# A change to a kernel

A Trainium2 kernel in raw Bass. Each change is traced through the code before it is run; then its result is given, and at the end why.

## The inputs

From the reference program:

~~~python
kernel_name = 'mk_gnn_preln_d2_gnn_r32_1fde11'
~~~

The reference program's inputs, by name, type and shape:

~~~text
x: float32 [50000, 128]
src: int32 [25000]
dst: int32 [25000]
edge_type_4: int32 [25000]
node_type_3: int32 [50000]
L0_gnn_Wk: float32 [3, 128, 128]
L0_gnn_bk: float32 [3, 128]
L0_gnn_Wq: float32 [3, 128, 128]
L0_gnn_bq: float32 [3, 128]
L0_gnn_Wv: float32 [3, 128, 128]
L0_gnn_bv: float32 [3, 128]
L0_gnn_Wa: float32 [3, 128, 128]
L0_gnn_ba: float32 [3, 128]
L0_gnn_rel_pri: float32 [4, 8]
L0_gnn_rel_att: float32 [4, 8, 16, 16]
L0_gnn_rel_msg: float32 [4, 8, 16, 16]
L0_gnn_skip: float32 [3]
L0_gnn_ln_g: float32 [3, 128]
L0_gnn_ln_b: float32 [3, 128]
L1_gnn_W1: float32 [128, 128]
L1_gnn_b1: float32 [128]
L1_gnn_W2: float32 [128, 128]
L1_gnn_b2: float32 [128]
~~~

## The kernel

This version passes the check below. Parts that the changes do not touch are left out, as marked.

~~~python
from contextlib import ExitStack
import concourse.bass as bass
from concourse import mybir
F32 = mybir.dt.float32
BF16 = mybir.dt.bfloat16
FP16 = mybir.dt.float16
I32 = mybir.dt.int32
ALU = mybir.AluOpType
ACT = mybir.ActivationFunctionType
AX = mybir.AxisListType
P = 128
D = 128
N = 50000
E = 25000
TYPES = 3
RELS = 4
HEADS = 8
DK = D // HEADS
ET = -(-E // P)
EP = ET * P
HALF = ET // 2
U = 4
EG = ET // U
NT = -(-N // P)
NP = NT * P
# ... lines 26 to 35 stand in the diff
NW = 131
C_RA, C_NA, C_SO, C_SI, C_IDX, C_RSTD, C_NMR, C_TYPE = 128, 129, 130, 131, 132, 133, 134, 135
NJ = 4
NGR = -(-NT // NJ)
SKIP = 100000
RESET = -1.0e38
NB = 14
NC = ET // NB
BH = NB * HEADS
BC = NC * P
HW = 2 * (NB - 1) * HEADS + HEADS
EPS = 1e-5
SPLIT = 3
K9 = TYPES * SPLIT
CW = 129
# ... lines 51 to 56 stand in the diff
                       rel_msg, skip, ln_g, ln_b, W1, b1, W2, b2, out):
    top = ExitStack()
    with top, nc.allow_non_contiguous_dma(reason="small parameter and index lists"):
        def dram(name, shape, dt):
            return nc.dram_tensor(name, shape, dt, kind="Internal").ap()
        xt = dram("xt", [NP, RW], F32)
        xd_rows = dram("xd_rows", [EP, NW], F32)
# ... lines 64 to 70 stand in the diff
        keep_row = dram("keep_row", [EP], BF16)
        dst_pad = dram("dst_pad", [EP + P], I32)
        src_pad = dram("src_pad", [EP + P], I32)
        et_pad = dram("et_pad", [EP + P], I32)
        type_pad = dram("type_pad", [NP], I32)
        def sb_in(ctx):
            return lambda name, shape, dt: ctx.enter_context(nc.sbuf_tensor(name, shape, dt))
        def ps_in(ctx):
            return lambda name, shape, dt: ctx.enter_context(nc.psum_tensor(name, shape, dt))
        def sem_in(ctx):
            return lambda name: ctx.enter_context(nc.semaphore(name))
        def phase_sems(prefix=""):
            held = []
            def take(name):
                held.append(nc.alloc_semaphore(prefix + name))
                return held[-1]
            def clear():
                nc.all_engine_barrier()
                nc.clear_and_free_semaphores(held)
                nc.all_engine_barrier()
            return take, clear
        sb, sem = sb_in(top), sem_in(top)
# ... lines 93 to 96 left out
        kk9 = sb("kk9", [P, K9], F32)
        typ9 = sb("typ9", [K9, 1], F32)
        a3 = sb("a3", [P, TYPES], F32)
# ... lines 100 to 120 left out
        def aggregate(st, tmp, mean, var, link):
            nc.vector.tensor_tensor(tmp[:, 0], st[:, :, 1], st[:, :, 4], ALU.add)
            nc.vector.tensor_tensor(tmp[:, 1], st[:, :, 1], st[:, :, 4], ALU.subtract)
            link(nc.vector.tensor_tensor(tmp[:, 2], st[:, :, 2], st[:, :, 5], ALU.add))
            nc.vector.tensor_scalar(mean, tmp[:, 0], 0.5, None, ALU.mult)
            nc.vector.tensor_scalar(tmp[:, 2], tmp[:, 2], 1.0 / D, EPS, ALU.mult, ALU.add)
            link(nc.vector.scalar_tensor_tensor(tmp[:, 1], tmp[:, 1], 0.25, tmp[:, 1], ALU.mult, ALU.mult))
            return nc.vector.tensor_tensor(var, tmp[:, 1], tmp[:, 2], ALU.add)
        turn = {}
        def settle(eng, name):
            if name not in turn:
                turn[name] = sem(f"turn_{name}")
            eng.sem_inc(turn[name], 1)
        def sort_edges():
            with ExitStack() as ctx:
                lb = sb_in(ctx)
                ls, clear = phase_sems("sort_")
# ... lines 138 to 151 left out
                with nc.Block() as block:
                    @block.sync
                    def _(sp):
                        sp.dma_start(all_i[:], dst_pad[1:1 + P].partition_broadcast(P)).then_inc(row_in, 16)
                        with sp.Fori(1, ET) as t:
                            sp.wait_ge(row_set, t)
                            settle(sp, "sp")
                            sp.dma_start(all_i[:], dst_pad[bass.ds(t * P + 1, P)].partition_broadcast(P)).then_inc(row_in, 16)
                    @block.scalar
                    def _(act):
                        for k, pad in enumerate((dst_pad, src_pad, et_pad)):
                            act.dma_start(col_i[:, k], pad[1:1 + EP].rearrange("(t p) -> p t", p=P)).then_inc(cols_in, 16)
                    @block.tensor
                    def _(pe):
                        pe.wait_ge(cols_in, 48)
                        pe.nop()
                    @block.gpsimd
                    def _(pool):
                        pool.memset(earlier[:], 1.0).then_inc(tri, 1)
                        pool.wait_ge(tri, 1)
                        pool.affine_select(out=earlier[:], in_=earlier[:], compare_op=ALU.is_ge, fill=0.0, base=-1,
                                           pattern=[[-1, P]], channel_multiplier=1).then_inc(tri, 1)
                        with pool.Fori(0, ET) as t:
                            pool.wait_ge(ready, t + 1)
                            settle(pool, "pool")
                            for k, pad in enumerate((dst_pad, src_pad, et_pad)):
                                pool.indirect_dma_start(out=pad.rearrange("(n o) -> n o", o=1),
                                                        out_offset=bass.IndirectOffsetOnAxis(ap=place[:], axis=0),
                                                        in_=moved[:, k:k + 1], in_offset=None).then_inc(sent, 16)
                        pool.wait_ge(sent, 48 * ET)
                    @block.vector
                    def _(dve):
                        with dve.Fori(0, ET) as t:
                            dve.wait_ge(row_in, t * 16 + 16)
                            dve.tensor_scalar(all_f[:, bass.ds(t * P, P)], all_i[:], 0.5, None, ALU.add).then_inc(row_set, 1)
# ... lines 187 to 190 left out
                        def tile(t, first):
                            n = [0]
                            def link(ins):
                                n[0] += 1
                                ins.then_inc(step_v, 1)
                                dve.wait_ge(step_v, t * K + n[0])
# ... lines 197 to 205 left out
                            dve.sem_inc(ready, 1)
# ... lines 207 to 212 left out
        with ExitStack() as ctx:
            lb, lp = sb_in(ctx), ps_in(ctx)
            ls, clear = phase_sems("list_")
# ... lines 216 to 227 left out
            with nc.Block() as block:
                @block.sync
                def _(sp):
                    for pad, given in ((dst_pad, dst), (src_pad, src), (et_pad, edge_type)):
                        sp.dma_start(pad[1:1 + E].rearrange("(a b) -> a b", b=25),
                                     given.rearrange("(a b) -> a b", b=25)).then_inc(padded, 16)
                    sp.wait_ge(pads_set, 3)
                    for pad, k in ((dst_pad, 0), (src_pad, 0), (et_pad, 1)):
                        sp.dma_start(pad[0:1].rearrange("(o b) -> o b", o=1), pad_i[:, 1, 0:1]).then_inc(padded, 16)
                        sp.dma_start(pad[1 + E:EP + 3].rearrange("(o b) -> o b", o=1),
                                     pad_i[:, k, 0:EP + 2 - E]).then_inc(padded, 16)
                    sp.dma_start(type_pad[0:N].rearrange("(a b) -> a b", b=50),
                                 node_type.rearrange("(a b) -> a b", b=50)).then_inc(padded, 16)
                    sp.dma_start(type_pad[N:NP].rearrange("(o b) -> o b", o=1), pad_i[:, 1, 1:1 + NP - N]).then_inc(padded, 16)
                    sp.wait_ge(padded, 16 * 11)
                    for k in range(2):
                        sp.dma_start(pair_i[:, k], dst_pad[1 + k:1 + k + EP].rearrange("(p t) -> p t", p=P)).then_inc(pairs_in, 16)
                @block.gpsimd
                def _(pool):
                    pool.memset(pad_i[:, 0], N).then_inc(pads_set, 1)
                    pool.memset(pad_i[:, 1, 0:1], -1).then_inc(pads_set, 1)
                    pool.memset(pad_i[:, 1, 1:P], 0).then_inc(pads_set, 1)
                @block.vector
                def _(dve):
                    dve.memset(ones[:], 1.0).then_inc(falls_step, 1)
                    dve.wait_ge(pairs_in, 32)
                    dve.tensor_copy(pair_f[:], pair_i[:]).then_inc(falls_step, 1)
                    dve.wait_ge(falls_step, 2)
                    dve.tensor_tensor(falls[:], pair_f[:, 0], pair_f[:, 1], ALU.is_gt).then_inc(falls_step, 1)
                    dve.wait_ge(falls_step, 3)
                    dve.reduce_sum(falls_p[:], falls[:], AX.X).then_inc(falls_step, 1)
                    dve.wait_ge(summed, 1)
                    dve.tensor_copy(count[:], total[:]).then_inc(falls_step, 1)
                    dve.wait_ge(falls_step, 5)
                @block.tensor
                def _(pe):
                    pe.wait_ge(falls_step, 4)
                    nc.tensor.matmul(total[:], falls_p[:], ones[:], start=True, stop=True).then_inc(summed, 1)
# ... lines 266 to 269 left out
        with ExitStack() as ctx:
            lb, lp = sb_in(ctx), ps_in(ctx)
            ls, clear = phase_sems()
            rows = lb("rows", [HALF, 5, 2, P], I32)
# ... lines 274 to 279 left out
            ty_hot = lb("ty_hot", [P, TYPES, LO], BF16)
# ... lines 281 to 286 left out
            rowk = lb("rowk", [K9, 4], F32)
            rowk_i = lb("rowk_i", [K9, 1], I32)
            hot_hi = lb("hot_hi", [P, U, 2, P], BF16)
            hot_lo = lb("hot_lo", [P, U, 2, LO], BF16)
            deg = lb("deg", [P, 2, LO], F32)
            node_f = lb("node_f", [P, LO], F32)
            node_i = lb("node_i", [P, LO], I32)
            cum = lb("cum", [P, LO], F32)
            has = lb("has", [P, LO], F32)
            zero = lb("zero", [P, LO], F32)
            power = lb("power", [P, 2, LO], F32)
            at3 = lb("at3", [P, 3, LO], F32)
            upper = lb("upper", [P, P], F32)
            pri = lb("pri", [P, RELS], F32)
            bias_f = lb("bias_f", [SPLIT, TYPES * 3 * D], F32)
            bias_r = lb("bias_r", [SPLIT, TYPES * 3 * D], F32)
            bias_p = lb("bias_p", [SPLIT, SPLIT, TYPES * 3 * D], BF16)
            tab_f = lb("tab_f", [K9, CW + GW], F32)
            tab_r = lb("tab_r", [K9, CW + GW], F32)
            tab_p = lb("tab_p", [K9, SPLIT, CW + GW], BF16)
# ... lines 307 to 312 stand in the diff
            weights_in = ls("weights_in")
            rel_zero = ls("rel_zero")
            pool_c = ls("pool_c")
            vec = ls("vec")
# ... lines 317 to 322 left out
            tot_ready = ls("tot_ready")
            offs_ready = ls("offs_ready")
            powed = ls("powed")
            deg_ready = ls("deg_ready")
# ... lines 327 to 338 stand in the diff
                        sp.dma_start(rel_row[c * HALF:(c + 1) * HALF], rel_flag[:, :, c]).then_inc(stored, 16)
# ... lines 340 to 349 stand in the diff
                        act.dma_start(w_kv[:, t, 0], Wk[t]).then_inc(weights_in, 16)
                        act.dma_start(w_kv[:, t, 1], Wv[t]).then_inc(weights_in, 16)
                        act.dma_start(w_q[:, t], Wq[t]).then_inc(weights_in, 16)
                        act.dma_start(w_a[:, t], Wa[t]).then_inc(weights_in, 16)
# ... lines 354 to 357 left out
                    act.dma_start(a3[:], skip.partition_broadcast(P)).then_inc(sk_in, 16)
                    for t in range(TYPES):
                        r9 = slice(SPLIT * t, SPLIT * t + SPLIT)
                        act.dma_start(sk9[r9], skip[t:t + 1].partition_broadcast(SPLIT)).then_inc(sk_in, 16)
                        act.dma_start(tab_f[r9, 0:D], ba[t].partition_broadcast(SPLIT)).then_inc(weights_in, 16)
                        act.dma_start(tab_f[r9, CW:CW + D], ln_g[t].partition_broadcast(SPLIT)).then_inc(weights_in, 16)
                        act.dma_start(tab_f[r9, CW + D:CW + GW], ln_b[t].partition_broadcast(SPLIT)).then_inc(weights_in, 16)
                        at = 2 * D * t
                        act.dma_start(bias_f[:, at:at + D], bk[t].partition_broadcast(SPLIT)).then_inc(weights_in, 16)
                        act.dma_start(bias_f[:, at + D:at + 2 * D], bv[t].partition_broadcast(SPLIT)).then_inc(weights_in, 16)
                        at = 2 * D * TYPES + D * t
                        act.dma_start(bias_f[:, at:at + D], bq[t].partition_broadcast(SPLIT)).then_inc(weights_in, 16)
# ... lines 370 to 373 left out
                        act.dma_start(rel_v[hs, :, hs], rel_msg[:, h].rearrange("r d f -> d r f")).then_inc(weights_in, 16)
                        act.dma_start(pri[hs, :], rel_pri[:, h].partition_broadcast(DK)).then_inc(weights_in, 16)
                    act.wait_ge(sk_in, 16 * 4)
                    nc.scalar.activation(a3[:], a3[:], ACT.Exp, scale=-1.0).then_inc(exps, 1)
# ... lines 378 to 383 stand in the diff
                    pool.memset(rel_v[:], 0.0).then_inc(rel_zero, 1)
                    pool.memset(ident[:], 0.0).then_inc(pool_c, 1)
                    pool.memset(identb[:], 0.0).then_inc(pool_c, 1)
                    pool.memset(upper[:], 1.0).then_inc(pool_c, 1)
# ... lines 388 to 391 left out
                    pool.affine_select(out=upper[:], in_=upper[:], compare_op=ALU.is_ge, fill=0.0, base=-1,
                                       pattern=[[1, P]], channel_multiplier=-1).then_inc(pool_c, 1)
                    pool.iota(iota_i[:], [[1, LO]], base=0, channel_multiplier=0).then_inc(pool_c, 1)
# ... lines 395 to 400 stand in the diff
                    def link(ins):
                        n[0] += 1
                        ins.then_inc(vec, 1)
                        dve.wait_ge(vec, n[0])
                    dve.memset(zero[:], 0.0).then_inc(vec, 1)
                    dve.memset(ones3[:], 1.0).then_inc(vec, 1)
                    n[0] = 2
                    dve.wait_ge(pool_c, 10)
                    dve.tensor_copy(iota_h[:], iota_i[:]).then_inc(vec, 1)
                    dve.tensor_copy(iota3[:], iota_i[:, 0:4]).then_inc(vec, 1)
                    dve.tensor_copy(kk9[:], kk_i[:]).then_inc(vec, 1)
                    dve.tensor_copy(node_f[:], node_i[:]).then_inc(vec, 1)
                    n[0] += 4
                    link(dve.tensor_copy(rowk[:, 0:1], row_i[:]))
                    link(dve.tensor_scalar(rowk_i[:], rowk[:, 0:1], -1.0, 1.0 / SPLIT, ALU.add, ALU.mult))
                    link(dve.tensor_copy(typ9[:], rowk_i[:]))
                    link(dve.scalar_tensor_tensor(rowk[:, 1:2], typ9[:], -float(SPLIT), rowk[:, 0:1], ALU.mult, ALU.add))
                    dve.wait_ge(rows_in, 16 * 5)
                    link(dve.tensor_copy(rowf[:], rows[:]))
                    link(dve.tensor_tensor(flag[:, 1], rowf[:, 0], rowf[:, 1], ALU.is_equal))
# ... lines 421 to 427 left out
                    for c in range(2):
                        dve.tensor_copy(cols[:, :, c * HALF:(c + 1) * HALF], tp[c][:]).then_inc(vec, 1)
                    n[0] += 2
                    dve.wait_ge(vec, n[0])
                    for to, k in ((ends_i[:, :, 1], 0), (out_i[:], 1), (ends_i[:, :, 0], 2)):
                        dve.tensor_copy(to, cols[:, k]).then_inc(vec, 1)
                    n[0] += 3
                    dve.wait_ge(ty_in, 16)
                    for t in range(TYPES):
                        dve.tensor_scalar(ty_hot[:, t], ty_i[:], float(t), None, ALU.is_equal).then_inc(ty_ready, 1)
                    for s, k in ((0, 2), (1, 0)):
                        link(dve.tensor_scalar(hi_i[:, s], cols[:, k], -(LO - 1) / 2.0, 1.0 / LO, ALU.add, ALU.mult))
                        link(dve.tensor_copy(hilo[:, s, 0], hi_i[:, s]))
                        link(dve.scalar_tensor_tensor(hilo[:, s, 1], hilo[:, s, 0], -float(LO), cols[:, k], ALU.mult, ALU.add))
                    def hot(g, first, last):
                        for u in range(U):
                            t = g * U + u
                            if not first:
                                dve.wait_ge(hists, t - U + 1)
                            for s in range(2):
                                dve.tensor_scalar(hot_hi[:, u, s], iota_h[:, 0:P], hilo[:, s, 0, bass.ds(t, 1)], None,
                                                  ALU.is_equal).then_inc(hots, 1)
                                dve.tensor_scalar(hot_lo[:, u, s], iota_h[:], hilo[:, s, 1, bass.ds(t, 1)], None,
                                                  ALU.is_equal).then_inc(hots, 1)
                    edge_groups(dve, hot)
                    dve.wait_ge(exps, 2)
                    link(dve.tensor_scalar_add(a3[:], a3[:], 1.0))
                    link(dve.reciprocal(a3[:], a3[:]))
                    link(dve.tensor_scalar_add(sk9[:], sk9[:], 1.0))
                    link(dve.reciprocal(sk9[:], sk9[:]))
                    dve.wait_ge(weights_in, 16 * (16 + 18 + 3 * HEADS))
                    link(dve.tensor_scalar(pri[:], pri[:], DK ** -0.5, None, ALU.mult))
                    for r in range(RELS):
# ... lines 461 to 466 stand in the diff
                        link(dve.tensor_copy(p[:, 0], f[:]))
                        link(dve.tensor_tensor(r[:], f[:], p[:, 0], ALU.subtract))
                        link(dve.tensor_copy(p[:, 1], r[:]))
# ... lines 470 to 472 left out
                        for k in range(SPLIT):
                            link(dve.tensor_scalar(rowk[0:rows_n, 2:3], rowk[0:rows_n, part:part + 1], float(k), None, ALU.is_equal))
# ... lines 475 to 481 left out
                    dve.tensor_scalar_min(has[:], hist[1][:], 1.0).then_inc(vec, 1)
                    n[0] += 1
                    link(dve.tensor_tensor_scan(cum[:], hist[1][:], zero[:], 0.0, ALU.add, ALU.add))
                    dve.sem_inc(tot_ready, 1)
# ... lines 486 to 489 left out
                    link(dve.tensor_tensor(at3[:, 2], cum[:], node_f[:], ALU.add))
                    dve.wait_ge(powed, 1)
                    link(dve.reciprocal(power[:], power[:]))
                    link(dve.tensor_tensor(at3[:, 0:2], power[:], power[:], ALU.mult))
                    link(dve.tensor_tensor(at3[:, 0:2], at3[:, 0:2], deg[:], ALU.mult))
# ... lines 495 to 500 stand in the diff
                    pe.wait_ge(flags_ready, 1)
                    for c in range(2):
                        for k, at in enumerate((0, 1, 3, 4)):
                            nc.tensor.transpose(tp[c][:, k], rowf[:, at, c], ident[0:HALF, 0:HALF]).then_inc(tps, 1)
                    def product(g, first, last):
                        for u in range(U):
                            t = g * U + u
                            pe.wait_ge(hots, 4 * t + 4)
                            for s in range(2):
                                m = nc.tensor.matmul(hist[s][:], hot_hi[:, u, s], hot_lo[:, u, s],
                                                     start=first and u == 0, stop=last and u == U - 1)
                            m.then_inc(hists, 1)
# ... lines 513 to 632 stand in the diff
        msg_all = ab("msg_all", [P, EP], F32)
        what = ab("what", [BH, BC], F32)
        att_all = what
        def place_of(s):
            return (s % NB) * NC + s // NB
        with ExitStack() as ctx:
            lb = lambda n, shape, dt: ctx.enter_context(nc.sbuf_tensor(f"att_{n}", shape, dt))
            lp = lambda n, shape, dt: ctx.enter_context(nc.psum_tensor(f"att_{n}", shape, dt))
            ls, clear = phase_sems("att_")
            RX, RM, RN, RO, RB = 6, 4, 6, 5, 6
            xsd = lb("xsd", [P, RX, 2, RW], F32)
            hh = lb("hh", [P, 2, 2, D], F32)
            hm = lb("hm", [P, 2, 2, TYPES, P], F32)
            typesT = lb("typesT", [K9, 4, 2, P], BF16)
            mask_in_t = lb("mask_in_t", [P, RM, 2, TYPES, P], BF16)
# ... lines 648 to 665 left out
            mh = lb("mh4", [P, 2, NJ], F32)
# ... lines 667 to 702 left out
            with nc.Block() as block:
                @block.gpsimd
                def _(pool):
                    pool.memset(headw[:], 1.0).then_inc(made, 1)
                    pool.memset(mh[:], -0.5).then_inc(made, 1)
# ... lines 708 to 713 left out
                    for s in range(STEPS):
                        if on(s):
# ... lines 716 to 721 left out
                            for k in range(2):
                                pool.indirect_dma_start(
                                    out=xsd[:, v, k, :], out_offset=None, in_=xt,
                                    in_offset=bass.IndirectOffsetOnAxis(ap=ends_i[:, n, k:k + 1], axis=0)).then_inc(got[v], 16)
                        k = s - 2
                        if on(k):
                            v = k % RX
                            pool.wait_ge(got[v], k // RX * 32 + 32)
                            pool.tensor_copy(ats[:, place_of(k)], xsd[:, v, :, C_SO:C_IDX + 1]).then_inc(ats_ready, 1)
# ... lines 731 to 741 left out
                        if s % 2 == 0 and 0 <= c < NGR + 3:
# ... lines 743 to 756 left out
                            pool.tensor_tensor(nrs[b][:], nve[:], mh[:], ALU.pow).then_inc(rs_done, 1)
                @block.sync
                def _(sp):
                    for t in range(TYPES):
                        at = 2 * D * TYPES + D * t
                        sp.dma_start(bias9[SPLIT * t:SPLIT * t + SPLIT, 0:2], bias3[:, 2 * D * t:2 * D * (t + 1)].rearrange("k (a d) -> k a d", a=2)).then_inc(bias_in, 16)
                        sp.dma_start(bias9[SPLIT * t:SPLIT * t + SPLIT, 2], bias3[:, at:at + D]).then_inc(bias_in, 16)
                    def node_load(g):
                        n0, j = g * NJ * P, jn(g)
                        if g >= RN:
                            sp.wait_ge(r2_done, g - RN + 1)
                        sp.dma_start(nxr[g % RN][:, 0:j], xt[n0:n0 + j * P].rearrange("(p j) w -> p j w", p=P)[:, :, 0:NW]).then_inc(nx_in[g % RN], 16)
                        if g >= RO:
                            sp.wait_ge(gb_ready, 2 * (g - RO) + 2)
                        sp.dma_start(noh[g % RO][:, 0:j * P], node_hot[:, n0:n0 + j * P]).then_inc(noh_in[g % RO], 16)
                    for s in range(STEPS):
# ... lines 773 to 782 left out
                        if on(k):
                            n = place_of(k)
                            sp.wait_ge(types_out, k + 1)
                            sp.dma_start(type_row[n].rearrange("(e t) p -> t e p", e=2), typesT[0:K9:SPLIT, k % 4]).then_inc(trow_out[k % 4], 16)
# ... lines 787 to 800 left out
                        if s % 2 == 1 and og(g):
                            n0, j = g * NJ * P, jn(g)
                            sp.wait_ge(not_done, 2 * g + 2)
                            rows = (min(N, n0 + j * P) - n0) // j
                            sp.dma_start(out[n0:n0 + rows * j].rearrange("(p j) d -> p j d", j=j), not_[g % 2][0:rows, 0:j]).then_inc(not_out[g % 2], 16)
                        g = (s - 12) // 2
                        if s % 2 == 0 and og(g):
                            n0, j = g * NJ * P, jn(g)
                            sp.wait_ge(nhs_done, 2 * g + 2)
                            sp.dma_start(ta[EP + n0:EP + n0 + j * P].rearrange("(p j) d -> p j d", p=P), nhs[g % 2][:, 0:j]).then_inc(nhs_out[g % 2], 16)
# ... lines 811 to 816 left out
                def _(act):
                    for s in range(STEPS):
                        k = s - 8
                        if on(k):
                            n = place_of(k)
                            act.wait_ge(km_ready, k + 1)
                            nc.scalar.activation(msg_all[:, n * P:(n + 1) * P], msgp[:, 0], ACT.Copy).then_inc(msg_done, 1)
                        k = s - 3
                        if on(k):
# ... lines 826 to 829 left out
                            nc.scalar.activation(typesT[:, k % 4], tT[:, 0:2], ACT.Copy).then_inc(types_out, 1)
                        k = s - 10
                        if on(k) and k % NB == NB - 1:
                            c = k // NB
                            act.wait_ge(att_ready, k + 1)
                            nc.scalar.activation(att_all[:, c * P:(c + 1) * P], attc[:, 0], ACT.Copy).then_inc(att_done, 1)
# ... lines 836 to 847 left out
                        if on(k):
# ... lines 849 to 852 left out
                            for e in range(2):
                                nc.scalar.activation(hh[:, w, e], xsd[:, v, e, 0:D], ACT.Relu, bias=xsd[:, v, e, C_NMR:C_NMR + 1],
                                                     scale=xsd[:, v, e, C_RSTD:C_RSTD + 1]).then_inc(h_ready, 1)
                        k = s - 6
                        if on(k):
# ... lines 858 to 860 left out
                            nc.scalar.activation(qT[:, k % 3], qp[:, 0], ACT.Copy).then_inc(q_ready, 1)
# ... lines 862 to 882 left out
                def _(pe):
                    pe.wait_ge(made, 4)
                    pe.wait_ge(bias_in, 16 * 2 * TYPES)
                    for s in range(STEPS):
# ... lines 887 to 952 left out
                        if on(k):
# ... lines 954 to 957 left out
                            at = (NB - 1 - b) * HEADS
                            nc.tensor.matmul(attc[:, 0], headw[:, at:at + BH], prod[:, k % 2], start=b == 0, stop=b == NB - 1).then_inc(att_ready, 1)
                @block.vector
                def _(dve):
# ... lines 962 to 968 left out
                    def combine(k, u, at, done):
                        g = u // 2
                        c = g + 3 * k
                        dve.wait_ge(nst_done, at)
# ... lines 973 to 981 left out
                    def centre(c):
                        b = c % 2
                        dve.wait_ge(rs_done, c + 1)
                        if og(c - 3):
                            if og(c - 5):
                                dve.wait_ge(nhs_done, 2 * (c - 4))
                            dve.tensor_tensor(nsc[b][:], nrs[b][:, 1], nxr[(c - 3) % RN][:, :, C_SO], ALU.mult).then_inc(sc_done, 1)
# ... lines 989 to 1065 left out
        with ExitStack() as ctx:
            lb = lambda n, shape, dt: ctx.enter_context(nc.sbuf_tensor(f"soft_{n}", shape, dt))
            lp = lambda n, shape, dt: ctx.enter_context(nc.psum_tensor(f"soft_{n}", shape, dt))
            ls, clear = phase_sems("soft_")
# ... lines 1070 to 1083 left out
            with nc.Block() as block:
                @block.sync
                def _(sp):
                    for b in range(NB):
                        sp.dma_start(keepc[b * HEADS:(b + 1) * HEADS], keep_row[b * BC:(b + 1) * BC].partition_broadcast(HEADS)).then_inc(keep_in, 16)
                @block.gpsimd
                def _(pool):
                    pool.memset(expand[:], 1.0).then_inc(made, 1)
                    pool.wait_ge(made, 1)
                    pool.affine_select(out=expand[:], in_=expand[:], compare_op=ALU.is_ge, fill=0.0, base=DK - 1,
                                       pattern=[[-P, NB], [-1, P]], channel_multiplier=DK).then_inc(made, 1)
                    pool.wait_ge(made, 2)
                    pool.affine_select(out=expand[:], in_=expand[:], compare_op=ALU.is_ge, fill=0.0, base=0,
                                       pattern=[[P, NB], [1, P]], channel_multiplier=-DK).then_inc(made, 1)
                    pool.wait_ge(made, 3)
                @block.tensor
                def _(pe):
                    pe.wait_ge(ends_ready, 1)
                    nc.tensor.matmul(rowp[0][:, 0], top_m[:, BC:BC + 1], ident[0:BH, 0:BH], start=True, stop=True)
                    nc.tensor.matmul(rowp[0][:, 1], preset[:, BC - 1:BC], ident[0:BH, 0:BH], start=True, stop=True).then_inc(rows_ready, 1)
                    pe.wait_ge(line_ready, 1)
                    nc.tensor.matmul(colp[0][:], carry_b[:], one[:], start=True, stop=True).then_inc(col_ready, 1)
                    pe.wait_ge(ends_ready, 2)
                    nc.tensor.matmul(rowp[1][:, 0], total[:, BC:BC + 1], ident[0:BH, 0:BH], start=True, stop=True)
                    nc.tensor.matmul(rowp[1][:, 1], dhat[:, BC - 1:BC], ident[0:BH, 0:BH], start=True, stop=True).then_inc(rows_ready, 1)
                    pe.wait_ge(line_ready, 2)
                    nc.tensor.matmul(colp[1][:], carry_b[:], one[:], start=True, stop=True).then_inc(col_ready, 1)
                @block.scalar
                def _(act):
                    act.wait_ge(exp_ready, 1)
                    nc.scalar.activation(expd[:], expd[:], ACT.Exp).then_inc(exp_ready, 1)
                @block.vector
                def _(dve):
                    n = [0]
                    def link(ins):
                        n[0] += 1
                        ins.then_inc(ready, 1)
                        dve.wait_ge(ready, n[0])
# ... lines 1122 to 1160 left out
        with ExitStack() as ctx:
            lb = lambda n, shape, dt: ctx.enter_context(nc.sbuf_tensor(f"edge_{n}", shape, dt))
            lp = lambda n, shape, dt: ctx.enter_context(nc.psum_tensor(f"edge_{n}", shape, dt))
            ls, clear = phase_sems("edge_")
# ... lines 1165 to 1168 left out
            xr = [lb(f"xr{b}", [P, G, NW], F32) for b in four]
# ... lines 1170 to 1176 left out
            st = lb("st", [P, 2, G, 6], F32)
            mv = [[lb(f"mv{k}{b}", [P, G, 2], F32) for b in two] for k in two]
            ve = [[lb(f"ve{k}{b}", [P, G], F32) for b in two] for k in two]
            rstd = [[lb(f"rstd{k}{b}", [P, G], F32) for b in two] for k in two]
            nmr = [[lb(f"nmr{k}{b}", [P, G], F32) for b in two] for k in two]
            sc3 = [lb(f"sc3{b}", [P, G], F32) for b in two]
            mh = lb("mh", [P, G], F32)
# ... lines 1184 to 1192 left out
            wa_set, half_set = ls("wa_set"), ls("half_set")
# ... lines 1194 to 1202 left out
            with nc.Block() as block:
                @block.sync
                def _(sp):
                    def load(g):
                        if g >= 4:
                            sp.wait_ge(nm2, g - 3)
                        sp.dma_start(xr[g % 4][:], xd_rows[g * GC:(g + 1) * GC].rearrange("(t p) w -> p t w", p=P)).then_inc(xr_in[g % 4], 16)
                        if g >= 3:
                            sp.wait_ge(pg_ready, (g - 2) * 2)
                        for k in range(SPLIT):
                            sp.dma_start(oh[g % 3][k:K9:SPLIT].rearrange("t (n e) -> t n e", e=P),
                                         type_row[g * G:(g + 1) * G, TYPES:2 * TYPES].rearrange("n t e -> t n e")).then_inc(oh_in[g % 3], 16)
# ... lines 1215 to 1311 left out
                def _(pe):
                    def spread(g, ck):
                        j0, j1 = CK[ck]
                        at = (g * G + j0) * P % BC
# ... lines 1316 to 1362 left out
                def _(dve):
                    for t in range(TYPES):
                        dve.tensor_scalar(w_a[:, t], w_a[:, t], a3[:, t:t + 1], None, ALU.mult).then_inc(wa_set, 1)
                    def gathered(g, ck):
                        j0, j1 = CK[ck]
                        w = (j1 - j0) * P
                        at = (g * G + j0) * P
# ... lines 1370 to 1393 left out
                    stats = [0]
# ... lines 1395 to 1434 left out
        R = 14
# ... lines 1436 to 1438 left out
        def conv_phase(second):
            name = "conv2" if second else "conv1"
            ctx = ExitStack()
            with ctx:
                def lb(n, shape, dt):
                    return ctx.enter_context(nc.sbuf_tensor(f"{name}_{n}", shape, dt))
                def lp(n, shape, dt):
                    return ctx.enter_context(nc.psum_tensor(f"{name}_{n}", shape, dt))
                ls, clear = phase_sems(name + "_")
# ... lines 1448 to 1458 left out
                stored = [ls(f"stored{u}") for u in range(R)]
# ... lines 1460 to 1502 left out
                    def _(act):
                        for n in range(ET):
                            if second:
                                act.wait_ge(got[n % R], n // R * 16 + 16)
                                nc.scalar.activation(row[:, n % R], row[:, n % R], ACT.Copy, scale=ats[:, n:n + 1, 0, 0]).then_inc(scaled, 1)
                            else:
                                act.wait_ge(v_ready, n + 1)
                                nc.scalar.activation(res[:, n % R], res[:, n % R], ACT.Relu).then_inc(res_ready, 1)
# ... lines 1511 to 1583 left out
~~~

## The check

Each version is built for the chip and then run in the instruction-level simulator with its race detector on. The run must end, and the outputs must be finite and agree with the reference within bounds. A version can fail by a data race, a semaphore race, a deadlock, NaN or inf, wrong values, a read of memory that it has not written, or a refusal by the build. The simulator fills memory that was never written with NaN and refuses most reads of bytes that still belong to an earlier tile.

## Change 1, to the kernel above

~~~diff
--- before.py
+++ after.py
@@ -26,10 +26,9 @@
 LO = NT
 NG = 17
 NGROUPS = NT // NG
-GN = NG * P
-LASTN = N - (NGROUPS - 1) * GN
-LASTFULL = LASTN // NG
-LASTREST = LASTN - LASTFULL * NG
+TAIL = N - (P - 1) * LO
+RAGGED = TAIL // NG
+XB = 9
 TG = 7
 TGROUPS = ET // TG
 RW = 144
@@ -51,6 +50,8 @@
 GW = 256
 assert ET == NB * NC and NC % 7 == 0 and NGR * 2 == ET and (N - (NGR - 1) * NJ * P) % (NT - (NGR - 1) * NJ) == 0
 assert ET == 2 * HALF and ET == U * EG and NT == NG * NGROUPS and ET == TG * TGROUPS
+def type_cols(rows):
+    return rows[:, :, C_TYPE:C_TYPE + K9]
 def bcast(ap, shape):
     return ap.to_broadcast(shape)
 def hgt_then_graphconv(nc, x, src, dst, edge_type, node_type, Wk, bk, Wq, bq, Wv, bv, Wa, ba, rel_pri, rel_att,
@@ -64,7 +65,6 @@
         ta = dram("ta", [EP + NP, D], F32)
         t1 = dram("t1", [EP + 1, D], F32)
         x1_rows = dram("x1_rows", [EP, D], F32)
-        attr = dram("attr", [3, NP], F32)
         type_row = dram("type_row", [ET, 2 * TYPES, P], BF16)
         node_hot = dram("node_hot", [K9, NP], BF16)
         rel_row = dram("rel_row", [ET, RELS, P], BF16)
@@ -307,6 +307,13 @@
             sk9 = lb("sk9", [K9, 1], F32)
             t1d = lb("t1d", [1, D], F32)
             tp = [lp(f"tp{i}", [P, 4, HALF], F32) for i in range(2)]
+            xr = [lb(f"xr{b}", [P, NG, RW], F32) for b in range(XB)]
+            st = [lb(f"st{b}", [P, NG, 6], F32) for b in range(2)]
+            mv = [lb(f"mv{b}", [P, NG], F32) for b in range(2)]
+            ve = [lb(f"ve{b}", [P, NG], F32) for b in range(2)]
+            mh = lb("mh", [P, NG], F32)
+            tmp = lb("tmp", [P, 3, NG], F32)
+            om = lb("om", [P, LO], F32)
             hist = [lp(f"hist{i}", [P, LO], F32) for i in range(2)]
             offs = lp("offs", [P, 1], F32)
             rows_in = ls("rows_in")
@@ -327,12 +334,32 @@
             flags_ready = ls("flags_ready")
             stored = ls("stored")
             ty_in, ty_ready = ls("ty_in"), ls("ty_ready")
+            loaded = [ls(f"loaded{b}") for b in range(XB)]
+            written = [ls(f"written{b}") for b in range(XB)]
+            t1d_set, half_set, pad_set = ls("t1d_set"), ls("half_set"), ls("pad_set")
+            type_done, so_done, var_ready, rstd_ready, row_ready = (
+                ls("type_done"), ls("so_done"), ls("var_ready"), ls("rstd_ready"), ls("row_ready"))
+            AHEAD = XB - 3
+            xt_g = xt.rearrange("(p l) w -> p l w", p=P)
             with nc.Block() as block:
                 @block.sync
                 def _(sp):
                     for k, (pad, at) in enumerate(((dst_pad, 1), (dst_pad, 0), (dst_pad, 2), (src_pad, 1), (et_pad, 1))):
                         sp.dma_start(rows[:, k], pad[at:at + EP].rearrange("(c q r) -> q c r", c=2, q=HALF)).then_inc(rows_in, 16)
                     sp.dma_start(ty_i[:], type_pad.rearrange("(p l) -> p l", p=P)).then_inc(ty_in, 16)
+                    def load(g):
+                        b, l0 = g % XB, g * NG
+                        n = min(max(TAIL - l0, 0), NG)
+                        if g >= XB:
+                            sp.wait_ge(written[b], g // XB * 16)
+                        if n < NG:
+                            sp.wait_ge(pad_set, g - RAGGED + 1)
+                        sp.dma_start(xr[b][0:P - 1, :, 0:D], x[0:(P - 1) * LO].rearrange("(p l) d -> p l d", l=LO)[:, l0:l0 + NG]).then_inc(loaded[b], 16)
+                        if n:
+                            at = (P - 1) * LO + l0
+                            sp.dma_start(xr[b][P - 1:P, 0:n, 0:D], x[at:at + n].rearrange("(p l) d -> p l d", p=1)).then_inc(loaded[b], 16)
+                    for g in range(XB):
+                        load(g)
                     sp.wait_ge(flags_ready, 1)
                     sp.dma_start(keep_row.rearrange("(c q r) -> q c r", c=2, q=HALF), keep_flag[:]).then_inc(stored, 16)
                     for c in range(2):
@@ -340,10 +367,11 @@
                     sp.wait_ge(ty_ready, 3)
                     for k in range(SPLIT):
                         sp.dma_start(node_hot.rearrange("(t k) (p l) -> k p t l", k=SPLIT, p=P)[k], ty_hot[:]).then_inc(stored, 16)
-                    sp.wait_ge(deg_ready, 1)
-                    for k in range(3):
-                        sp.dma_start(attr[k].rearrange("(p l) -> p l", p=P), at3[:, k]).then_inc(stored, 16)
-                    sp.wait_ge(stored, 16 * 9)
+                    sp.wait_ge(t1d_set, 1)
+                    sp.dma_start(t1[EP:EP + 1], t1d[:]).then_inc(stored, 16)
+                    for g in range(XB, NGROUPS):
+                        load(g)
+                    sp.wait_ge(stored, 16 * 7)
                 @block.scalar
                 def _(act):
                     for t in range(TYPES):
@@ -378,6 +406,24 @@
                     nc.scalar.activation(sk9[:], sk9[:], ACT.Exp, scale=-1.0).then_inc(exps, 1)
                     act.wait_ge(tot_ready, 1)
                     nc.scalar.activation(power[:], deg[:], ACT.Sqrt).then_inc(powed, 1)
+                    act.wait_ge(deg_ready, 1)
+                    def degrees(g):
+                        b = g % XB
+                        if g >= XB:
+                            act.wait_ge(written[b], g // XB * 16)
+                        nc.scalar.activation(xr[b][:, :, C_SO:C_IDX + 1].rearrange("p j k -> p k j"), at3[:, :, g * NG:(g + 1) * NG],
+                                             ACT.Copy).then_inc(so_done, 1)
+                    for g in range(AHEAD):
+                        degrees(g)
+                    for g in range(NGROUPS):
+                        act.wait_ge(so_done, g + 1)
+                        act.wait_ge(type_done, g + 1)
+                        act.wait_ge(row_ready, g + 1)
+                        act.dma_start(xt_g[:, g * NG:(g + 1) * NG], xr[g % XB][:]).then_inc(written[g % XB], 16)
+                        if g + AHEAD < NGROUPS:
+                            degrees(g + AHEAD)
+                    for b in range(XB):
+                        act.wait_ge(written[b], 16 * ((NGROUPS - b + XB - 1) // XB))
                 @block.gpsimd
                 def _(pool):
                     pool.memset(rel_k[:], 0.0).then_inc(rel_zero, 1)
@@ -395,6 +441,28 @@
                     pool.iota(kk_i[:], [[1, TYPES], [0, SPLIT]], base=0, channel_multiplier=0).then_inc(pool_c, 1)
                     pool.iota(row_i[:], [[1, 1]], base=0, channel_multiplier=1).then_inc(pool_c, 1)
                     pool.iota(node_i[:], [[1, LO]], base=EP, channel_multiplier=LO).then_inc(pool_c, 1)
+                    pool.memset(mh[:], -0.5).then_inc(half_set, 1)
+                    pool.wait_ge(half_set, 1)
+                    pool.wait_ge(ty_ready, 3)
+                    def kinds(g):
+                        b = g % XB
+                        if g >= XB:
+                            pool.wait_ge(written[b], g // XB * 16)
+                        pool.tensor_copy(type_cols(xr[b][:]).rearrange("p j (t k) -> p j t k", k=SPLIT),
+                                         ty_hot[:, :, g * NG:(g + 1) * NG].rearrange("p t (j o) -> p j t o", o=1).to_broadcast(
+                                             [P, NG, TYPES, SPLIT])).then_inc(type_done, 1)
+                        if g >= RAGGED:
+                            pool.wait_ge(type_done, g + 1)
+                            pool.wait_ge(rstd_ready, g - AHEAD + 1)
+                            pool.memset(xr[b][96:P, :, 0:D], 0.0).then_inc(pad_set, 1)
+                            pool.wait_ge(pad_set, g - RAGGED + 1)
+                    for g in range(AHEAD):
+                        kinds(g)
+                    for g in range(NGROUPS):
+                        pool.wait_ge(var_ready, g + 1)
+                        pool.tensor_tensor(xr[g % XB][:, :, C_RSTD], ve[g % 2][:], mh[:], ALU.pow).then_inc(rstd_ready, 1)
+                        if g + AHEAD < NGROUPS:
+                            kinds(g + AHEAD)
                 @block.vector
                 def _(dve):
                     n = [0]
@@ -461,6 +529,11 @@
                         link(dve.tensor_scalar(rel_k[:, r], rel_k[:, r], pri[:, r:r + 1], None, ALU.mult))
                     link(dve.tensor_scalar_max(rb2_all[:], b2_all[:], 0.0))
                     link(dve.tensor_scalar_max(t1d[:], b1_all[0:1], 0.0))
+                    dve.sem_inc(t1d_set, 1)
+                    link(dve.tensor_scalar(om[:], ty_hot[:, 0], a3[:, 0:1], None, ALU.mult))
+                    link(dve.scalar_tensor_tensor(om[:], ty_hot[:, 1], a3[:, 1:2], om[:], ALU.mult, ALU.add))
+                    link(dve.scalar_tensor_tensor(om[:], ty_hot[:, 2], a3[:, 2:3], om[:], ALU.mult, ALU.add))
+                    link(dve.tensor_scalar(om[:], om[:], -1.0, 1.0, ALU.mult, ALU.add))
                     link(dve.tensor_scalar(tab_f[:, 0:D], tab_f[:, 0:D], sk9[:], None, ALU.mult))
                     link(dve.tensor_scalar(tab_f[:, D:CW], sk9[:], -1.0, 1.0, ALU.mult, ALU.add))
                     for f, r, p, o, part in ((bias_f, bias_r, bias_p, bias3, 0), (tab_f, tab_r, tab_p, tab9, 1)):
@@ -495,6 +568,27 @@
                     link(dve.tensor_scalar(at3[:, 0:2], at3[:, 0:2], -0.5, 1.5, ALU.mult, ALU.add))
                     link(dve.tensor_tensor(at3[:, 0:2], at3[:, 0:2], power[:], ALU.mult))
                     dve.sem_inc(deg_ready, 1)
+                    def finish(g):
+                        b = g % XB
+                        oms = om[:, g * NG:(g + 1) * NG]
+                        dve.wait_ge(rstd_ready, g + 1)
+                        link(dve.scalar_tensor_tensor(xr[b][:, :, C_NMR], mv[g % 2][:], -1.0, xr[b][:, :, C_RSTD], ALU.mult, ALU.mult))
+                        dve.tensor_tensor(xr[b][:, :, C_RA], xr[b][:, :, C_RSTD], oms, ALU.mult).then_inc(vec, 1)
+                        n[0] += 1
+                        dve.tensor_tensor(xr[b][:, :, C_NA], xr[b][:, :, C_NMR], oms, ALU.mult).then_inc(row_ready, 1)
+                    for g in range(NGROUPS):
+                        b = g % XB
+                        parts = sum(2 if h * NG < TAIL else 1 for h in range(b, g + 1, XB))
+                        dve.wait_ge(loaded[b], parts * 16)
+                        if g >= 2:
+                            dve.wait_ge(row_ready, g - 1)
+                        for j in range(NG):
+                            m = dve.bn_stats(st[g % 2][:, j], xr[b][:, j, 0:D])
+                        link(m)
+                        aggregate(st[g % 2], tmp, mv[g % 2][:], ve[g % 2][:], link).then_inc(var_ready, 1)
+                        if g >= 1:
+                            finish(g - 1)
+                    finish(NGROUPS - 1)
                 @block.tensor
                 def _(pe):
                     pe.wait_ge(pool_c, 6)
@@ -513,120 +607,6 @@
                     edge_groups(pe, product)
                     pe.wait_ge(tot_ready, 1)
                     nc.tensor.matmul(offs[:], upper[:], cum[:, LO - 1:LO], start=True, stop=True).then_inc(offs_ready, 1)
-            with nc.Block() as block:
-                @block.sync
-                def _(sp):
-                    sp.dma_start(t1[EP:EP + 1], t1d[:]).then_inc(stored, 16)
-                    sp.wait_ge(stored, 16 * 10)
-            clear()
-        def node_groups(eng, body):
-            body(0, 0, True, False)
-            body(1, 1, True, False)
-            with eng.Fori(1, (NGROUPS - 1) // 2) as i:
-                body(2 * i, 0, False, False)
-                body(2 * i + 1, 1, False, False)
-            body(NGROUPS - 1, 0, False, True)
-        with ExitStack() as ctx:
-            lb = sb_in(ctx)
-            ls, clear = phase_sems()
-            xr = [lb(f"xr{b}", [P, NG, RW], F32) for b in range(2)]
-            ar = [lb(f"ar{b}", [P, 3, NG], F32) for b in range(2)]
-            ty = [lb(f"ty{b}", [P, NG], I32) for b in range(2)]
-            st = [lb(f"st{b}", [P, NG, 6], F32) for b in range(2)]
-            mv = [lb(f"mv{b}", [P, NG], F32) for b in range(2)]
-            ve = [lb(f"ve{b}", [P, NG], F32) for b in range(2)]
-            mh = lb("mh", [P, NG], F32)
-            tmp = lb("tmp", [P, 3, NG], F32)
-            am = lb("am", [P, NG, TYPES], F32)
-            om = lb("om", [P, NG], F32)
-            half_set = ls("half_set")
-            loaded = [ls(f"loaded{b}") for b in range(2)]
-            written = [ls(f"written{b}") for b in range(2)]
-            stats = ls("stats")
-            var_ready = ls("var_ready")
-            rstd_ready = ls("rstd_ready")
-            row_ready = ls("row_ready")
-            pad_set = ls("pad_set")
-            with nc.Block() as block:
-                @block.sync
-                def _(sp):
-                    def load(g, b, first, last):
-                        if not first:
-                            sp.wait_ge(written[b], wr(g, b))
-                        if not last:
-                            sp.dma_start(xr[b][:, :, 0:D], x[bass.ds(g * GN, GN)].rearrange("(p j) d -> p j d", p=P)).then_inc(loaded[b], 16)
-                            sp.dma_start(ty[b][:], node_type[bass.ds(g * GN, GN)].rearrange("(p j) -> p j", p=P)).then_inc(loaded[b], 16)
-                        else:
-                            sp.wait_ge(pad_set, 1)
-                            n0 = g * GN
-                            n1 = n0 + LASTFULL * NG
-                            sp.dma_start(xr[b][0:LASTFULL, :, 0:D], x[n0:n1].rearrange("(p j) d -> p j d", j=NG)).then_inc(loaded[b], 16)
-                            sp.dma_start(xr[b][LASTFULL:LASTFULL + 1, 0:LASTREST, 0:D], x[n1:N].rearrange("(p j) d -> p j d", p=1)).then_inc(loaded[b], 16)
-                            sp.dma_start(ty[b][0:LASTFULL], node_type[n0:n1].rearrange("(p j) -> p j", j=NG)).then_inc(loaded[b], 16)
-                            sp.dma_start(ty[b][LASTFULL:LASTFULL + 1, 0:LASTREST], node_type[n1:N].rearrange("(p j) -> p j", p=1)).then_inc(loaded[b], 16)
-                        sp.dma_start(ar[b][:], attr[:, bass.ds(g * GN, GN)].rearrange("k (p j) -> p k j", p=P)).then_inc(loaded[b], 16)
-                    def wr(g, b):
-                        return (g - b) * 8
-                    node_groups(sp, load)
-                @block.scalar
-                def _(act):
-                    def write(g, b, first, last):
-                        act.wait_ge(row_ready, g + 1)
-                        act.dma_start(xt[bass.ds(g * GN, GN)].rearrange("(p j) w -> p j w", p=P), xr[b][:]).then_inc(written[b], 16)
-                    node_groups(act, write)
-                    act.wait_ge(written[0], 16 * (NGROUPS // 2 + 1))
-                    act.wait_ge(written[1], 16 * (NGROUPS // 2))
-                @block.gpsimd
-                def _(pool):
-                    pool.memset(mh[:], -0.5).then_inc(half_set, 1)
-                    pool.wait_ge(half_set, 1)
-                    def rstd(g, b, first, last):
-                        pool.wait_ge(var_ready, g + 1)
-                        settle(pool, "pool")
-                        pool.tensor_tensor(xr[b][:, :, C_RSTD], ve[b][:], mh[:], ALU.pow).then_inc(rstd_ready, 1)
-                    node_groups(pool, rstd)
-                @block.vector
-                def _(dve):
-                    def norm(g, b, first, last):
-                        if last:
-                            dve.wait_ge(written[b], 16 * (g // 2))
-                            dve.memset(xr[b][:], 0.0).then_inc(stats, 1)
-                            dve.memset(ty[b][:], 0).then_inc(stats, 1)
-                            dve.wait_ge(stats, 11 * g + 2)
-                            dve.sem_inc(pad_set, 1)
-                        s0 = g * 11 + (2 if last else 0)
-                        dve.wait_ge(loaded[b], (g - b) * 24 + (16 * 5 if last else 48))
-                        for j in range(NG):
-                            i = dve.bn_stats(st[b][:, j], xr[b][:, j, 0:D])
-                        i.then_inc(stats, 1)
-                        dve.wait_ge(stats, s0 + 1)
-                        k = [s0 + 1]
-                        def link(ins):
-                            k[0] += 1
-                            ins.then_inc(stats, 1)
-                            dve.wait_ge(stats, k[0])
-                        aggregate(st[b], tmp, mv[b][:], ve[b][:], link).then_inc(var_ready, 1)
-                        dve.tensor_tensor(xr[b][:, :, C_TYPE:C_TYPE + K9],
-                                          ty[b][:].rearrange("p (j o) -> p j o", o=1).to_broadcast([P, NG, K9]),
-                                          kk9[:].rearrange("p (o t) -> p o t", o=1).to_broadcast([P, NG, K9]),
-                                          ALU.is_equal).then_inc(stats, 1)
-                        dve.tensor_copy(xr[b][:, :, C_SO:C_IDX + 1].rearrange("p j k -> p k j"), ar[b][:]).then_inc(stats, 1)
-                        dve.wait_ge(stats, s0 + 5)
-                        dve.tensor_tensor(am[:], xr[b][:, :, C_TYPE:C_TYPE + K9].rearrange("p j (t k) -> p j t k", k=SPLIT)[:, :, :, 0],
-                                          a3[:].rearrange("p (o t) -> p o t", o=1).to_broadcast([P, NG, TYPES]), ALU.mult).then_inc(stats, 1)
-                        dve.wait_ge(stats, s0 + 6)
-                        dve.reduce_sum(om[:], am[:], AX.X).then_inc(stats, 1)
-                        dve.wait_ge(stats, s0 + 7)
-                        dve.tensor_scalar(om[:], om[:], -1.0, 1.0, ALU.mult, ALU.add).then_inc(stats, 1)
-                        dve.wait_ge(rstd_ready, g + 1)
-                        dve.scalar_tensor_tensor(xr[b][:, :, C_NMR], mv[b][:], -1.0, xr[b][:, :, C_RSTD], ALU.mult,
-                                                 ALU.mult).then_inc(stats, 1)
-                        dve.wait_ge(stats, s0 + 9)
-                        dve.tensor_tensor(xr[b][:, :, C_RA], xr[b][:, :, C_RSTD], om[:], ALU.mult).then_inc(stats, 1)
-                        dve.tensor_tensor(xr[b][:, :, C_NA], xr[b][:, :, C_NMR], om[:], ALU.mult).then_inc(stats, 1)
-                        dve.wait_ge(stats, s0 + 11)
-                        dve.sem_inc(row_ready, 1)
-                    node_groups(dve, norm)
             clear()
         att_ctx = ExitStack()
         ab = sb_in(att_ctx)
~~~

### Trace

1. The diff by hunk.
 - Constants: `GN`, `LASTN`, `LASTFULL`, `LASTREST` go; `TAIL`, `RAGGED`, `XB` arrive.
 - `type_cols` is new; DRAM `attr` goes.
 - Phase tensors gain nine `xr`, plus two each of `st`, `mv`, `ve`, and `mh`, `tmp`, `om`. Nine `loaded`, nine `written` and eight single semaphores arrive.
 - sync: `load(g)`, `t1` store moved, final `stored` count 16*7.
 - scalar: `degrees(g)` and the `xt` writes. gpsimd: `kinds(g)`, pads, `pow`. vector: `om`, statistics, `finish`.
 - The second Block and the whole former node phase go.

2. Numbers. NT = 391, LO = 391, NG = 17, NGROUPS = 23. TAIL = 50000 - 127*391 = 343, RAGGED = 20, AHEAD = 6. In `load`, n is 17 for g 0..19, 3 for g = 20 (l0 = 340), and 0 for g = 21, 22. For g = 20, `at` = 49657 + 340 = 49997, and three rows end exactly at 50000. The other source `x[0:49657]` splits into 127 by 391. No index runs out of bounds.

3. Does the layout stay consistent? The old groups put nodes at g*GN + p*17 + j. The new ones use node p*391 + l through `xt_g = xt.rearrange("(p l) w -> p l w", p=P)`. `ty_i` is read as `"(p l) -> p l"`, `node_i` uses `channel_multiplier=LO`, and removed `attr` was stored as `(p l)` from `at3`. All four agree, so the rows hold the same values.

4. Is every byte of `xr` written before the `xt` store? Columns 0..127 come from the loads, 128 and 129 from `finish`, 130..132 from `degrees`, 133 from pool's `pow`, 134 from `finish`, 135..143 from `kinds`. RW = 144, so all are covered. Partition 127 in the ragged groups takes `pool.memset(xr[b][96:P, :, 0:D], 0.0)`. That also covers partitions 96..126, and the load of rows 0..126 waits `pad_set` at `g - RAGGED + 1` = 1, 2, 3 before overwriting them. Pad rows then have variance EPS and a finite `pow`. No NaN enters.

5. Are the `loaded` counts right? For g = 0 the wait is 2*16 = 32. For g = 9, 64. For g = 20 (b = 2: h = 2, 11, 20; 340 < 343) 96. For g = 21 (b = 3) 2+2+1 = 5, so 80, matching one DMA since n = 0. For g = 22 (b = 4) 80. Two DMAs share one semaphore, and the Trainium skill's DMA page warns that a partial count says nothing. Each wait is for the full total, and the next load of that slot waits `written[b]`, so no later increment can fill it.

6. Can `written[b]` be met early? Load 9 waits 16 on `written[0]`, load 18 waits 32. The second increment comes from the store of group 9, which needs load 9, `kinds(9)` and `degrees(9)` first. Final waits: b = 0 gives 31//9 = 3 (groups 0, 9, 18), b = 4 gives 3 (4, 13, 22), b = 5 gives 2. These match the stores.

7. Does the store race a writer? `act.dma_start(xt_g...)` follows `so_done`, `type_done` and `row_ready`, each at g + 1. `row_ready` sits on the NA instruction, issued after RA on VectorE, a strict FIFO by the Trainium skill's PSUM page. It also carries `rstd_ready` (pool) and `loaded` (DMA), since vector waited on both. The five column writers touch disjoint bytes.

8. Slot reuse across `mv` and `ve`, two deep. Iteration g writes `ve[g % 2]`, last read by `pow(g-2)`. `finish(g-2)` ran in iteration g-1 and waited `rstd_ready` at g-1. `mv` is read by `finish(g-2)` and covered by `dve.wait_ge(row_ready, g - 1)`. Closed.

9. Vector read-after-write. The skill warns that DRAIN does not protect same-engine reads. `st` is followed by `link(m)`. NMR is linked before NA reads it. The four `om` steps are linked. `ty_hot` carries `ty_ready`, not `vec`; is its read by `om` covered? Many later linked instructions on that FIFO engine finish in between. `a3` is linked at the reciprocal. The count n takes +1 for RA, while NA goes to `row_ready`, so n matches `vec`.

10. Deadlock? sync issues loads 0..8, then waits `flags_ready`, `ty_ready`, `t1d_set`, all produced by vector before its group loop. In steady state pool iteration g runs `kinds(g+6)`, waiting for the store of g-3. That store needs `finish(g-3)` in vector iteration g-2, which needs `pow(g-3)`, already issued. Act iteration g waits `finish(g)`, done in vector iteration g+1, needing load g+1, which needs the store of g-8. At g = 14, `kinds(20)` waits `rstd_ready` 15, satisfied by the `pow(14)` just before. Load 20 waits for pad 1, which follows. The last `finish(22)` stands after the loop. No cycle.

11. Stores and clear. `stored`: keep 1, rel 2, node_hot 3, t1 1 = 7. `t1d_set` follows a linked maximum. The old `deg_ready` wait on sync moved to scalar, before `at3` is read.

12. Legality. The pool copy takes bf16 `ty_hot` to fp32 with partition plus three free dims, all SBUF, and `ty_ready` 3 is waited first. The memset starts at partition 96. `degrees` is an ACT Copy over [128, 3, 17]. PSUM tensors are unchanged. The 127-partition load uses one DMA engine with about 2159 rows, far below 65,535.

13. Space. `xr` takes 9*17*144*4 = 88128 bytes, the other additions about 2.9 KB. The visible phase tensors come to very roughly 80 KB. Several allocations are left out, so the total cannot be formed, but nothing printed pushes it past about 208 KiB.

14. Weighing. No certain fault appears in order, count or index. The riskiest new access is the ragged load over the pad memset, closed by `sp.wait_ge(pad_set, g - RAGGED + 1)`. What remains is SBUF space with unseen tensors. The forecast is a pass.

Verdict before the run: it passes the check (chance of passing: 80 in 100).

### Result

The version passed the check. It also gave the right result on a Trainium2 chip.

## Why change 1 passed

A near version failed with a data race:

~~~text
RaceCondition: Serialization hazard (Pool instruction with Q7 core 6 writing SBUF partitions 96-111 then Pool instruction with Q7 core 0 writing SBUF partitions 96-111): the earlier instruction is Pool instruction #57 and engine Pool is only synchronized with Pool instructions through #52 when the current instruction issues; two Q7 cores both reading, or both writing, the same 16 SBUF partitions at the same time can corrupt data and hang the Pool engine (seen on trn2 hardware). Make the Pool engine wait for the earlier instruction's completion before it issues the current one.
Earlier instruction:
[cut]
~~~

From that version to this one:

~~~diff
--- before.py
+++ after.py
@@ -453,5 +453,8 @@
                                              [P, NG, TYPES, SPLIT])).then_inc(type_done, 1)
                         if g >= RAGGED:
+                            pool.wait_ge(type_done, g + 1)
+                            pool.wait_ge(rstd_ready, g - AHEAD + 1)
                             pool.memset(xr[b][96:P, :, 0:D], 0.0).then_inc(pad_set, 1)
+                            pool.wait_ge(pad_set, g - RAGGED + 1)
                     for g in range(AHEAD):
                         kinds(g)
~~~

The place that could most easily break is the Pool engine's ragged pad. `pool.memset(xr[b][96:P, :, 0:D], 0.0)` starts at partition 96, so Q7 core 0 serves 96-111, while a Pool instruction starting at partition 0 gives those partitions to core 6. Different columns do not help: by the message, two cores both writing the same 16 partitions at once is the hazard.

Three lines order it. `pool.wait_ge(type_done, g + 1)` waits 21, 22, 23 for the copies of groups 20, 21, 22. `pool.wait_ge(rstd_ready, g - AHEAD + 1)` waits 15, 16, 17, which covers the `pow` just issued (14, 15, 16). `pool.wait_ge(pad_set, g - RAGGED + 1)` then holds the next `pow`, which starts at partition 0, until the memset is done.

The near version lacks exactly these lines, and its message names core 6 then core 0 on partitions 96-111. The memset is therefore the later instruction. The earlier, Pool instruction #57, is likely `pow` 14 or the type copy of group 20; the printed part does not name it. Removing only the last wait is not run.

The deciding rule comes from the message. The GPSIMD page agrees that consecutive Pool instructions are not a barrier between cores.

The trace in hindsight. The forecast was right, but no step tested the deciding risk. Step 12 noted "The memset starts at partition 96" without asking which core serves it, and step 10 treated `rstd_ready` 15 only as a deadlock question. Step 14 named the load over the memset as riskiest.

Step 13 is false: "very roughly 80 KB" for the visible phase tensors. The printed ones, before the additions, come to about 57 KB. That step also rests on left-out allocations; the build's acceptance settles the space doubt. The group, `loaded`, `written` and `stored` counts recompute correctly.

To carry over. When a new Pool instruction starts at a partition other than 0 beside Pool instructions starting at 0, map each one's Q7 cores from its own start. Then check for completion waits on both sides, even where the columns are disjoint.
